# Softmax normalization deferred past the value product: denominators for four head groups collected, inverted, broadcast through DRAM and applied to the attention output

A Trainium2 kernel in Tile, reviewed for correctness before it was run.

## The reference

~~~python
import numpy as np
import jax
import jax.numpy as jnp
def _softmax(x, axis=-1):
    return jax.nn.softmax(x, axis=axis)
def _gelu(x):
    return jax.nn.gelu(x, approximate=True)
def _silu(x):
    return jax.nn.silu(x)
def _sigmoid(x):
    return jax.nn.sigmoid(x)
def _layernorm(x, axis=-1, eps=1e-05):
    m = jnp.mean(x, axis=axis, keepdims=True)
    v = jnp.var(x, axis=axis, keepdims=True)
    return (x - m) / jnp.sqrt(v + eps)
def _scatter_add(tgt, idx, src, axis=0):
    return tgt.at[idx].add(src)
def _segment_sum(src, seg, n):
    return jax.ops.segment_sum(src, seg, n)
kernel_name = 'mk_xattn_seq_d1_seqx_r4_d89dcf'
def setup_inputs(seed: int=0):
    np.random.seed(seed)
    _w = jnp.asarray
    def _rec_inputs():
        import jax
        import jax.numpy as jnp
        _rk = jax.random.key(seed)
        x = -0.000125 + 0.9999 * jax.random.normal(jax.random.fold_in(_rk, 1), (8, 256, 1024), jnp.float32)
        _lenS = 256 - jax.random.randint(jax.random.fold_in(_rk, 7), (8,), 0, max(1, 256 // 4) + 1, jnp.int32)
        _lenS2 = 256 - jax.random.randint(jax.random.fold_in(_rk, 8), (8,), 0, max(1, 256 // 4) + 1, jnp.int32)
        _ctx_4096P = jax.random.normal(jax.random.fold_in(_rk, 11), (8, 16, 1024), jnp.float32)
        _ctx_4096c = jax.random.dirichlet(jax.random.fold_in(_rk, 511), 0.3 * jnp.ones((16,), jnp.float32), (8, 256))
        _ctx_4096t = jnp.einsum('bsk,bkd->bsd', _ctx_4096c, _ctx_4096P)
        _ctx_4096t = _ctx_4096t * jax.lax.rsqrt(jnp.mean(jnp.square(_ctx_4096t)) + 1e-12) * 0.953939
        ctx_4096 = 0.000227908 + 0.99994 * (_ctx_4096t + 0.3 * jax.random.normal(jax.random.fold_in(_rk, 611), (8, 256, 1024), jnp.float32))
        _validS = jnp.arange(256)[None, :] < _lenS[:, None]
        _validS2 = jnp.arange(256)[None, :] < _lenS2[:, None]
        _causal = jnp.tril(jnp.ones((256, 256), dtype=bool))
        mask_BxS2_bf1 = jnp.ones((8, 256), dtype=bool)
        return (x, ctx_4096, mask_BxS2_bf1)
    x, ctx_4096, mask_BxS2_bf1 = _rec_inputs()
    def _L0_xattn_setup():
        import jax, jax.numpy as jnp
        import numpy as np
        HIDDEN = 1024
        HEADS = 32
        HEAD_DIM = HIDDEN // HEADS
        LN_EPS = 1e-05
        def _split_heads(x):
            B, S, _ = x.shape
            return x.reshape(B, S, HEADS, HEAD_DIM).transpose(0, 2, 1, 3)
        key = jax.random.key(seed)
        ks = jax.random.split(key, 7)
        B, S, SLOTS = (2, 1024, 128)
        hidden_states = jax.random.normal(ks[0], (B, S, HIDDEN), dtype=jnp.float32)
        memory_keys = jax.random.normal(ks[1], (B, SLOTS, HIDDEN), dtype=jnp.float32)
        memory_values = jax.random.normal(ks[2], (B, SLOTS, HIDDEN), dtype=jnp.float32)
        attention_mask = jnp.ones((B, SLOTS), dtype=jnp.bool_)
        Wq = jax.random.normal(ks[3], (HIDDEN, HIDDEN), dtype=jnp.float32) / np.sqrt(HIDDEN)
        Wout = jax.random.normal(ks[4], (HIDDEN, HIDDEN), dtype=jnp.float32) / np.sqrt(HIDDEN)
        ln_gamma = jnp.ones((HIDDEN,), dtype=jnp.float32)
        ln_beta = jnp.zeros((HIDDEN,), dtype=jnp.float32)
        return dict(hidden_states=hidden_states, memory_keys=memory_keys, memory_values=memory_values, attention_mask=attention_mask, Wq=Wq, Wout=Wout, ln_gamma=ln_gamma, ln_beta=ln_beta)
    _L0_xattn_all = _L0_xattn_setup()
    _L0_xattn_in = {k: v for k, v in _L0_xattn_all.items() if k in ('Wq', 'Wout', 'ln_gamma', 'ln_beta')}
    del _L0_xattn_all
    return {'x': x, 'ctx_4096': ctx_4096, 'mask_BxS2_bf1': mask_BxS2_bf1, 'L0_xattn_Wq': _L0_xattn_in['Wq'], 'L0_xattn_Wout': _L0_xattn_in['Wout'], 'L0_xattn_ln_gamma': _L0_xattn_in['ln_gamma'], 'L0_xattn_ln_beta': _L0_xattn_in['ln_beta']}
def reference(x, ctx_4096, mask_BxS2_bf1, L0_xattn_Wq, L0_xattn_Wout, L0_xattn_ln_gamma, L0_xattn_ln_beta):
    import jax
    import jax.numpy as jnp
    def _L0_xattn_ref(hidden_states, memory_keys, memory_values, attention_mask, Wq, Wout, ln_gamma, ln_beta):
        import jax, jax.numpy as jnp
        import numpy as np
        HIDDEN = 1024
        HEADS = 32
        HEAD_DIM = HIDDEN // HEADS
        LN_EPS = 1e-05
        def _split_heads(x):
            B, S, _ = x.shape
            return x.reshape(B, S, HEADS, HEAD_DIM).transpose(0, 2, 1, 3)
        residual = hidden_states
        mu = jnp.mean(hidden_states, axis=-1, keepdims=True)
        var = jnp.var(hidden_states, axis=-1, keepdims=True)
        x = (hidden_states - mu) * jax.lax.rsqrt(var + LN_EPS) * ln_gamma + ln_beta
        Q = _split_heads(x @ Wq.T)
        K = _split_heads(memory_keys)
        V = _split_heads(memory_values)
        scale = HEAD_DIM ** (-0.5)
        scores = jnp.einsum('bhsd,bhtd->bhst', Q, K) * scale
        mask = attention_mask[:, None, None, :]
        scores = jnp.where(mask, scores, -jnp.inf)
        probs = jax.nn.softmax(scores, axis=-1)
        attn = jnp.einsum('bhst,bhtd->bhsd', probs, V)
        B, _, S, _ = attn.shape
        attn = attn.transpose(0, 2, 1, 3).reshape(B, S, HIDDEN)
        out = attn @ Wout.T
        return residual + out
    x = _L0_xattn_ref(x, ctx_4096, ctx_4096, mask_BxS2_bf1, L0_xattn_Wq, L0_xattn_Wout, L0_xattn_ln_gamma, L0_xattn_ln_beta)
    return x
_drawn_inputs = setup_inputs
def setup_inputs(seed=0):
    import zlib
    import numpy as np
    out = dict(_drawn_inputs(seed))
    spreads = {'L0_xattn_ln_gamma': (1.0, 0.2), 'L0_xattn_ln_beta': (0.0, 0.362)}
    factors = {}
    for name, (base, spread) in spreads.items():
        noise = np.random.default_rng([zlib.crc32(name.encode()), seed]).standard_normal(out[name].shape)
        drawn = base * np.exp(spread * noise) if base else spread * noise
        out[name] = jnp.asarray(drawn.astype(out[name].dtype))
    for name, factor in factors.items():
        out[name] = (out[name] * factor).astype(out[name].dtype)
    return out
~~~

## The kernel before

This version passed the check below.

~~~python
import math
from contextlib import ExitStack
from functools import partial
import concourse.bass as bass
import concourse.tile as tile
from concourse import mybir
from concourse.bass import ds, ts
from concourse.masks import make_identity
from concourse._compat import with_exitstack
F32 = mybir.dt.float32
U8 = mybir.dt.uint8
AF = mybir.ActivationFunctionType
ALU = mybir.AluOpType
P = 128
HEADS = 32
LN_EPS = 1e-5
MASKED = 3.0e38
NO_SCORE = 1.0e38
@with_exitstack
def xattn_kernel(
    ctx: ExitStack,
    tc: tile.TileContext,
    x: bass.AP,
    kv: bass.AP,
    mask: bass.AP,
    wq_: bass.AP,
    woT: bass.AP,
    gamma_beta: bass.AP,
    out: bass.AP,
):
    nc = tc.nc
    B, S, D = x.shape
    T = mask.shape[2]
    HD = D // HEADS
    NC = D // P
    NQ = NC
    NH = P // HD
    NS = S // P
    NT = T // P
    NO = D // 512
    K = 32
    NA = P // K
    NI = T // (2 * K)
    assert NH == 4 and NS == 2 and NT == 2 and S == 256 and T == 256 and NA == 4
    NEG_SCALE = -1.0 / math.sqrt(HD)
    N = B * NQ
    const = ctx.enter_context(tc.tile_pool(name="const", bufs=1))
    xp = ctx.enter_context(tc.tile_pool(name="xp", bufs=2))
    rp = ctx.enter_context(tc.tile_pool(name="rp", bufs=4))
    lnp = ctx.enter_context(tc.tile_pool(name="lnp", bufs=2))
    kp = ctx.enter_context(tc.tile_pool(name="kp", bufs=2))
    vp = ctx.enter_context(tc.tile_pool(name="vp", bufs=2))
    atp = ctx.enter_context(tc.tile_pool(name="atp", bufs=3))
    ep = ctx.enter_context(tc.tile_pool(name="ep", bufs=4))
    ptp = ctx.enter_context(tc.tile_pool(name="ptp", bufs=3))
    asp = ctx.enter_context(tc.tile_pool(name="asp", bufs=3))
    up = ctx.enter_context(tc.tile_pool(name="up", bufs=1))
    sm = ctx.enter_context(tc.tile_pool(name="sm", bufs=8))
    dram = ctx.enter_context(tc.tile_pool(name="dram", bufs=1, space=bass.MemoryType.DRAM))
    PS = bass.MemoryType.PSUM
    ps_s = ctx.enter_context(tc.tile_pool(name="ps_s", bufs=4, space=PS))
    ps_v = ctx.enter_context(tc.tile_pool(name="ps_v", bufs=2, space=PS))
    ps_q = ctx.enter_context(tc.tile_pool(name="ps_q", bufs=1, space=PS))
    ps_o = ctx.enter_context(tc.tile_pool(name="ps_o", bufs=1, space=PS))
    NK = D // P // 2
    ring = const.tile([P, NK, NK, P], F32, tag="ring", name="ring")
    ident = ring[:, 0, 0, :]
    make_identity(nc, ident)
    mhalf = const.tile([P, NS], F32, tag="mhalf", name="mhalf")
    nc.gpsimd.memset(mhalf, -0.5)
    ctx.enter_context(tc.manual_schedule())
    busy = ps_s.tile([P, P], F32, tag="sc", name="busy")
    for _ in range(32):
        nc.tensor.transpose(busy, ident, ident)
    xs, ks, vs, rs = {}, {}, {}, {}
    def load_x(b, s, h=None):
        if b not in xs:
            xs[b] = xp.tile([P, NS, D], F32, tag="x", name=f"x_{b}")
        cols = ds(0, D) if h is None else ts(h, 512)
        nc.sync.dma_start(xs[b][:, s, cols], x[b, ts(s, P), cols])
    def load_k(n):
        b, g = divmod(n, NQ)
        ks[n] = kp.tile([P, 2, T], F32, tag="k", name=f"k_{n}")
        nc.sync.dma_start(
            ks[n], kv[b, g // 2, :, : 2 * T].rearrange("p (g t) -> p g t", g=2)
        )
    def load_v(n):
        b, g = divmod(n, NQ)
        vs[n] = vp.tile([P, NI, 2 * P], F32, tag="v", name=f"v_{n}")
        nc.sync.dma_start(
            vs[n], kv[b, g // 2, :, 2 * T :].rearrange("p (i v) -> p i v", i=NI)
        )
    def load_res(b, s, h):
        rs[b, s, h] = rp.tile([P, 512], F32, tag="r", name=f"r_{b}_{s}_{h}")
        nc.sync.dma_start(rs[b, s, h], x[b, ts(s, P), ts(h, 512)])
    gb = const.tile([P, 2 * NC], F32, tag="gb", name="gb")
    gam, bet = gb[:, :NC], gb[:, NC:]
    gs = const.tile([P, NC], F32, tag="gs", name="gs")
    qa = const.tile([P, NQ, S + 1], F32, tag="qa", name="qa")
    wq = const.tile([P, NC, NC, P], F32, tag="wq", name="wq")
    sums_x = const.tile([P, 2, NK, NA, K], F32, tag="sx", name="sx")
    kept = {
        name: dram.tile([P, NK, NK * P], F32, tag=name, name=f"kept_{name}")
        for name in ("T1", "B11", "T3")
    }
    wo = const.tile([P, 7, NK, 512], F32, tag="wo", name="wo")
    B11, B21, B22, T1, T2, T3, T4 = range(7)
    B12 = T1
    def load_wq(o):
        nc.sync.dma_start(wq[:, o], wq_[o])
    def load_wo(which, pair):
        k, h = {B11: (0, 0), B21: (1, 0), B12: (0, 1), B22: (1, 1)}[which]
        rows = woT[ds((NK * k + 2 * pair) * P, 2 * P), ts(h, 512)]
        nc.sync.dma_start(
            wo[:, which, ts(pair, 2)], rows.rearrange("(c p) q -> p c q", c=2)
        )
    def sum_wo(which, c):
        a, b, op = {
            T3: (B22, B12, ALU.subtract), T2: (T3, B11, ALU.add),
            T4: (B21, T2, ALU.subtract), T1: (B12, B11, ALU.subtract),
        }[which]
        nc.gpsimd.tensor_tensor(wo[:, which, c], wo[:, a, c], wo[:, b, c], op)
    mks = {}
    def load_mask(b):
        mk = sm.tile([P, 2, T], U8, tag="mk", name=f"mk_{b}", bufs=1)
        nc.sync.dma_start(mk, mask[:, b : b + 2].to_broadcast([P, 2, T]))
        mks[b], mks[b + 1] = mk[:, 0], mk[:, 1]
    nc.scalar.activation(gs[:, :NS], mhalf, AF.Exp)
    nc.scalar.dma_start(gb, gamma_beta)
    load_x(0, 0, 0)
    load_x(0, 0, 1)
    load_x(0, 1)
    load_wq(0)
    load_k(0)
    load_mask(0)
    load_x(1, 0)
    load_wq(1)
    load_x(1, 1)
    for o in range(2, 5):
        load_wq(o)
    load_k(2)
    load_v(0)
    for o in range(5, 8):
        load_wq(o)
    for which, pair in ((B12, 0), (B22, 0), (B11, 0), (B12, 1), (B22, 1), (B11, 1)):
        load_wo(which, pair)
    xnTs, mvs, rstds = {}, {}, {}
    sts = {}
    def ln_stats(b, s, parts=range(3), later=None):
        if s == 0 and 0 in parts:
            mvs[b] = sm.tile([P, NS, 2], F32, tag="mv", name=f"mv_{b}", bufs=2)
            rstds[b] = sm.tile([P, NS], F32, tag="rstd", name=f"rstd_{b}", bufs=2)
        if 0 in parts:
            sts[b, s] = sm.tile([P, 2, 6], F32, tag="st", name=f"st_{b}_{s}", bufs=2)
        for h in range(2):
            if h in parts:
                nc.vector.bn_stats(sts[b, s][:, h, :], xs[b][:, s, ts(h, 512)])
        if 2 not in parts:
            return
        nc.vector.bn_aggr(mvs[b][:, s, :], sts[b, s].rearrange("p h k -> p (h k)"))
        ve = sm.tile([P, 1], F32, tag="ve", name=f"ve_{b}_{s}", bufs=2)
        nc.vector.tensor_scalar(ve, mvs[b][:, s, 1:2], LN_EPS, None, ALU.add)
        def pow_():
            nc.gpsimd.tensor_tensor(rstds[b][:, s : s + 1], ve, mhalf[:, :1], ALU.pow)
        if later is None:
            pow_()
        else:
            later.append(pow_)
    def ln_norm(b, s, engine):
        if engine is nc.scalar:
            shift = sm.tile([P, 1], F32, tag="shift", name=f"shift_{b}_{s}", bufs=2)
            nc.gpsimd.tensor_scalar(
                shift, mvs[b][:, s, 0:1], rstds[b][:, s : s + 1], -1.0, ALU.mult, ALU.mult
            )
            engine.activation(
                xs[b][:, s, :], xs[b][:, s, :], AF.Identity,
                bias=shift, scale=rstds[b][:, s : s + 1],
            )
            return
        engine.tensor_scalar(
            xs[b][:, s, :], xs[b][:, s, :], mvs[b][:, s, 0:1], rstds[b][:, s : s + 1],
            ALU.subtract, ALU.mult,
        )
    xnT0 = lnp.tile([P, NC, S + 1], F32, tag="xnT", name="xnT_0")
    xnTs[0] = lambda c: xnT0[:, c, :]
    px0 = {}
    def transpose_x0(s, diag=None):
        pool, tag, k = (ps_v, "pv", NC // 2) if diag is None else (ps_s, "sc", 2)
        for g in range(NC // k):
            pt = pool.tile([P, k, P], F32, tag=tag, name=f"px0_{s}_{g}")
            for i in range(k):
                px0[s, k * g + i] = pt[:, i, :]
                chunk = xs[0][:, s, ts(k * g + i, P)]
                if diag is None:
                    nc.tensor.transpose(pt[:, i, :], chunk, ident)
                else:
                    nc.tensor.matmul(pt[:, i, :], chunk, diag, start=True, stop=True)
    def copy_x0(s, c, engine):
        to, pt = xnT0[:, c, ts(s, P)], px0[s, c]
        g, b = gam[:, c : c + 1], bet[:, c : c + 1]
        if engine is nc.scalar:
            nc.scalar.activation(to, pt, AF.Identity, bias=b, scale=g)
        else:
            nc.vector.tensor_scalar(to, pt, g, b, ALU.mult, ALU.add)
    def first_q(s, chunks=range(NC)):
        if s == 0:
            pqs[0] = ps_q.tile([P, 512], F32, tag="pq", name="pq_0")
        cols = ds(0, P) if s == 0 else ds(P, P + 1)
        for c in chunks:
            nc.tensor.matmul(
                pqs[0][:, cols], wq[:, 0, c, :], xnT0[:, c, cols],
                start=(c == chunks[0]), stop=(c == chunks[-1]),
            )
        nc.scalar.activation(qa[:, 0, cols], pqs[0][:, cols], AF.Copy, scale=NEG_SCALE)
    xes, px1 = {}, {}
    def transpose_x1(p):
        if p == 0:
            tile_ = lnp.tile([P, NC * (S + 1)], F32, tag="xnT", name="xnT_1")
            px1["to"] = tile_[:, : NC * S].rearrange("p (c t) -> p c t", c=NC)
            xnTs[1] = lambda c: px1["to"][:, c, :]
        pt = px1[p] = ps_v.tile([P, 2, S], F32, tag="pv", name=f"px1_{p}")
        for i in range(2):
            for s in range(NS):
                nc.tensor.transpose(pt[:, i, ts(s, P)], xs[1][:, s, ts(2 * p + i, P)], ident)
    def copy_x1(p):
        nc.scalar.copy(px1["to"][:, ts(p, 2), :], px1.pop(p))
    def blocks_x(b, s):
        if s == 0:
            xes[b] = xp.tile([P, NA, NC, NS, K], F32, tag="x", name=f"xe_{b}")
        nc.vector.transpose(
            xes[b][:, :, :, s, :],
            xs[b][:, s, :].rearrange("p (c q k) -> p q c k", c=NC, q=NA),
        )
    def move_x(b, part):
        if 0 in part:
            tile_ = lnp.tile([P, NC * (S + 1)], F32, tag="xnT", name=f"xnT_{b}")
            xnT = tile_[:, : NC * S].rearrange(
                "p (a c s k) -> p a c s k", a=NA, c=NC, s=NS
            )
            to_move[b] = xnT
            xnTs[b] = lambda c: xnT[:, :, c, :, :]
        for i in part:
            a, q = i % NA, (i + i // NA) % NA
            nc.sync.dma_start(to_move[b][ts(q, K), a], xes[b][ts(a, K), q])
    to_move, pqs = {}, {}
    def make_q(n, second=False, chunks=range(NC)):
        b, o = divmod(n, NQ)
        if chunks[0] == 0:
            if second:
                bank = ps_o.tile([P, 512], F32, tag="po", name=f"pq_{n}")
            else:
                bank = ps_q.tile([P, 512], F32, tag="pq", name=f"pq_{n}")
            pqs[n] = bank[:, : S + 1] if b == 0 else bank[:, :S]
        for c in chunks:
            nc.tensor.matmul(
                pqs[n], wq[:, o, c, :], xnTs[b](c), start=(c == 0), stop=(c == NC - 1),
            )
    def copy_q(n):
        b, o = divmod(n, NQ)
        if b == 0:
            nc.scalar.activation(qa[:, o], pqs.pop(n), AF.Copy, scale=NEG_SCALE)
        elif b == 1:
            nc.scalar.activation(
                qa[:, o, :S], pqs.pop(n), AF.Identity, bias=qa[:, o, S : S + 1],
            )
        else:
            nc.scalar.activation(
                qa[:, o, :S].rearrange("p (s a k) -> p a s k", s=NS, a=NA),
                pqs.pop(n).rearrange("p (a s k) -> p a s k", s=NS, a=NA),
                AF.Identity, bias=qa[:, o, S : S + 1],
            )
    def fold(o):
        nc.gpsimd.tensor_tensor(
            wq[:, o], wq[:, o], gs.unsqueeze(2).to_broadcast([P, NC, P]), ALU.mult
        )
    SPLIT = 2
    SOON, LATE = 0, NK
    W_AT = {"B12": (SOON, 0), "B22": (SOON, NK), "B11": (LATE, 0), "B21": (LATE, NK),
            "T2": (SOON, 0), "T4": (LATE, 0)}
    def weights(name, o):
        if name == "ring":
            return ring[:, o]
        first, k = W_AT[name]
        return wq[:, first + o, ds(k, NK)]
    def sum_wq(to, o):
        to, a, b = {
            "T1": ("ring", "B12", "B11"), "T2": ("T2", "B22", "ring"),
            "T3": ("ring", "T2", "B11"), "T4": ("T4", "B21", "T2"),
        }[to]
        nc.gpsimd.tensor_tensor(weights(to, o), weights(a, o), weights(b, o), ALU.subtract)
    def keep_wq(name, half):
        pair = ts(half, 2)
        if name in ("T1", "T3"):
            nc.sync.dma_start(kept[name][:, pair], ring[:, pair].rearrange("p o c q -> p o (c q)"))
        else:
            first, k = W_AT[name]
            nc.sync.dma_start(
                kept[name][:, pair].rearrange("p o (c q) -> p o c q", c=NK),
                wq[:, ds(first + 2 * half, 2), ds(k, NK)],
            )
    def load_ring(name, half):
        pair = ts(half, 2)
        nc.sync.dma_start(ring[:, pair].rearrange("p o c q -> p o (c q)"), kept[name][:, pair])
    Q_PRODUCTS = (
        ("S1", "ring", True), ("S4", "B22", False), ("A11", "ring", True), ("S2", "T2", False),
        ("S3", "ring", False), ("A22", "T4", False), ("A12", "B21", True),
    )
    def x_part(b, name):
        if name in ("S1", "S3"):
            return sums_x[:, 0]
        if name == "S2":
            return sums_x[:, 1]
        s, k = {"A11": (0, 0), "A12": (0, 1), "A21": (1, 0), "A22": (1, 1), "S4": (1, 0),
                "P1": (0, 0)}[name]
        return to_move[b][:, :, ts(k, NK), s, :].rearrange("p a c k -> p c a k")
    def sum_x(b, name):
        one, two, op = {
            "S1": ("A21", "A22", ALU.add), "S2": ("S1", "A11", ALU.subtract),
            "S4": ("A12", "S2", ALU.subtract), "S3": ("A22", "S2", ALU.subtract),
        }[name]
        nc.gpsimd.tensor_tensor(x_part(b, name), x_part(b, one), x_part(b, two), op)
    def query_product(b, p):
        name, which, begins = Q_PRODUCTS[p]
        if b == SPLIT and name == "A11":
            which = "B11"
        if begins:
            pqs[b] = ps_q.tile([P, NK, P], F32, tag="pq", name=f"pq_{b}_{name}")
        x_ = x_part(b, name)
        for o in range(NK):
            w = weights(which, o)
            for c in range(NK):
                nc.tensor.matmul(
                    pqs[b][:, o, :], w[:, c], x_[:, c], start=begins and o + c == 0,
                    stop=c == NK - 1, skip_group_check=True,
                )
    def copy_product(b, p):
        first, s = ((SOON, 1), (SOON, 0), (LATE, 0), (SOON, 0), (SOON, 1), (LATE, 1), (LATE, 0))[p]
        to = qa[:, first : first + NK, ts(s, P)]
        if p in (0, 1, 2, 5):
            for o in range(NK):
                nc.scalar.activation(
                    x_part(b, "P1")[:, o] if p == 2 else to[:, o],
                    pqs[b][:, o, :].rearrange("p (a k) -> p a k", a=NA) if p == 2 else pqs[b][:, o, :],
                    AF.Identity, bias=qa[:, first + o, S : S + 1],
                )
        elif p == 6:
            nc.vector.tensor_tensor(
                to.rearrange("p o (a k) -> p o a k", a=NA),
                pqs[b].rearrange("p o (a k) -> p o a k", a=NA), x_part(b, "P1"), ALU.add,
            )
        else:
            nc.vector.tensor_tensor(to, pqs[b], to, ALU.add)
    mbs, scs, pTs, pvs, ats, pos = {}, {}, {}, {}, {}, {}
    def mask_bias(b):
        mbs[b] = sm.tile([P, T], F32, tag="mb", name=f"mb_{b}", bufs=1)
        nc.vector.tensor_scalar(mbs[b], mks.pop(b), 1.0, -MASKED, ALU.subtract, ALU.mult)
    def scores(n, part=range(NS)):
        if 0 in part:
            scs[n] = [
                ps_s.tile([P, NS, T], F32, tag="sc", name=f"sc_{n}_{j}") for j in range(NH)
            ]
        for s in part:
            for j in range(NH):
                r = slice(j * HD, (j + 1) * HD)
                nc.tensor.matmul(
                    scs[n][j][:, s, :], qa[r, n % NQ, ts(s, P)], ks[n - n % 2][r, n % 2, :],
                    start=True, stop=True,
                )
    def softmax(*args):
        for _ in softmax_parts(*args):
            pass
    tails = []
    BY_ACT = range(1, 2 * NQ)
    BY_DVE = range(NQ, 2 * NQ)
    def softmax_parts(n, copies=(), ahead=(), between=(), hooks={}, fill=()):
        fill = list(fill)
        def fill_in():
            if fill:
                fill.pop(0)()
        pss = scs[n]
        pT = pTs[n] = ptp.tile([P, 2, NI, NH, NS, K], F32, tag="pT", name=f"pT_{n}")
        pc = asp.tile([P, NI, NH, NS, K], F32, tag="pc", name=f"pc_{n}")
        es, mns, dens = {}, {}, {}
        def exps(j, part=range(NS)):
            if 0 in part:
                es[j] = ep.tile([P, NS, T], F32, tag="e", name=f"e_{n}_{j}")
                mns[j] = sm.tile([P, NS], F32, tag="mn", name=f"mn_{n}_{j}")
                dens[j] = sm.tile([P, NS], F32, tag="den", name=f"den_{n}_{j}")
            e, mn, den = es[j], mns[j], dens[j]
            for s in part:
                nc.vector.tensor_tensor_reduce(
                    out=e[:, s, :], in0=pss[j][:, s, :], in1=mbs[n // NQ], scale=1.0,
                    scalar=NO_SCORE, op0=ALU.add, op1=ALU.min, accum_out=mn[:, s : s + 1],
                )
                nc.scalar.activation(
                    e[:, s, :], e[:, s, :], AF.Exp, bias=mn[:, s : s + 1], scale=-1.0,
                    accum_out=den[:, s : s + 1],
                )
        def normalize(j):
            rden = sm.tile([P, NS], F32, tag="rden", name=f"rden_{n}_{j}")
            nc.vector.reciprocal(rden, dens[j])
            for s in range(NS):
                if j == NH - 1 and n in BY_ACT:
                    nc.scalar.activation(
                        es[j][:, s, :], es[j][:, s, :], AF.Copy, scale=rden[:, s : s + 1]
                    )
                    continue
                engine = nc.vector if j == 1 and n in BY_DVE else nc.gpsimd
                engine.tensor_scalar(
                    es[j][:, s, :], es[j][:, s, :], rden[:, s : s + 1], 1.0,
                    ALU.mult, ALU.mult,
                )
        def blocks(j):
            nc.vector.transpose(
                pT[:, :, :, j, :, :].rearrange("p a i s k -> p (a i) s k"),
                es[j].rearrange("p s (b t) -> p b s t", t=K),
            )
        def aside(j):
            nc.scalar.copy(pc[:, :, ts(j, 2)], pT[:, 1, :, ts(j, 2)])
        if n == 0:
            for j in range(NH - 1):
                exps(j, (0,))
            yield
            exps(NH - 1, (0,))
            fill_in()
            yield
            for j in range(NH):
                exps(j, (1,))
            normalize(0)
            fill_in()
        else:
            exps(0)
            while tails:
                tails.pop()()
            for done in list(pvs):
                copy_at(done)
            exps(1)
            for hook in hooks.get("soon", ()):
                hook()
            exps(2)
            normalize(0)
            exps(3)
        if n <= NQ + 1:
            for copy in copies:
                copy()
        for hook in hooks.get(0, ()):
            hook()
        normalize(1)
        fill_in()
        if n in BY_DVE:
            normalize(2)
        blocks(0)
        for hook in hooks.get(1, ()):
            hook()
        if n not in BY_DVE:
            normalize(2)
        fill_in()
        if n in BY_ACT:
            normalize(3)
        blocks(1)
        aside(0)
        if n not in BY_ACT:
            normalize(3)
        fill_in()
        blocks(2)
        while fill:
            fill_in()
        if n > NQ + 1:
            for copy in copies:
                copy()
        def tail():
            blocks(3)
            aside(1)
            for r in range(2):
                nc.sync.dma_start(pT[ts(2 * r, K), 1], pT[ts(2 * r + 1, K), 0])
            for load in between:
                load()
            for r in range(2):
                nc.sync.dma_start(pT[ts(2 * r + 1, K), 0], pc[ts(2 * r, K)])
        for load in ahead:
            load()
        if n < NQ or n > N - NQ:
            tails.append(tail)
        else:
            tail()
        yield
    def values(n):
        pvs[n] = [
            ps_v.tile([P, 2, NS, K], F32, tag="pv", name=f"pv_{n}_{r}") for r in range(2)
        ]
        pT = pTs.pop(n)
        for i in range(NI):
            for j in range(NH):
                for r in range(2):
                    nc.tensor.matmul(
                        pvs[n][r][j * HD : (j + 1) * HD],
                        vs[n - n % 2][ts(r, 2 * K), i, ds(n % 2 * P + j * HD, HD)],
                        pT[ts(r, 2 * K), :, i, j, :, :],
                        start=(i == 0), stop=(i == NI - 1),
                    )
    def copy_at(n):
        b, c = divmod(n, NQ)
        k, c = divmod(c, NK)
        if c == 0:
            ats[b, k] = atp.tile([P, NK, NS, NA, K], F32, tag="at", name=f"at_{b}_{k}")
        for r, pv in enumerate(pvs.pop(n)):
            nc.scalar.copy(
                ats[b, k][:, c, :, ts(r, 2), :], pv.rearrange("p a s k -> p s a k")
            )
    PRODUCTS = (
        ("A11", B11, True), ("A12", B21, False), ("S2", T2, True), ("S3", T3, False),
        ("A22", T4, False), ("S1", T1, True), ("S4", B22, False),
    )
    P1_ASIDE = (0, 1, 2, 3, 4, 5)
    STEPS = ((0, 0, 0), (0, 7, 0), (0, 1, 2), (0, 2, 2), (0, 2, 1), (0, 1, 2), (0, 0, 3), (0, 1, 2),
             (0, 2, 0))
    ENDS = ((0, 0, 2), (0, 0, 5), (0, 0, 5)) + ((0, 0, 4),) * 4 + ((0, 0, 0),)
    ENDS_TO = {2: (0, 0), 3: (0, 1), 4: (1, 1), 5: (1, 0), 6: (1, 1), 7: (0, 1)}
    def steps_of(b):
        if b == B - 2:
            return ENDS
        return STEPS
    assert all(sum(map(sum, steps_of(b))) == len(PRODUCTS) * NK for b in range(B - 1))
    def operand(b, name):
        if name in ("S2", "S1"):
            return s2s[b]
        s, k = {"A11": (0, 0), "A12": (0, 1), "A21": (1, 0), "A22": (1, 1),
                "S3": (1, 0), "S4": (0, 1)}[name]
        return ats[b, k][:, :, s].rearrange("p c a k -> p c (a k)")
    def sum_at(b, name, c=slice(0, NK)):
        if name == "S2" and c.start == 0:
            s2s[b] = up.tile([P, NK, P], F32, tag="s2", name=f"s2_{b}")
        one, two, op = {
            "S3": ("A11", "A21", ALU.subtract), "S2": ("A22", "S3", ALU.subtract),
            "S1": ("S2", "A11", ALU.add), "S4": ("A12", "S2", ALU.subtract),
        }[name]
        nc.gpsimd.tensor_tensor(
            operand(b, name)[:, c], operand(b, one)[:, c], operand(b, two)[:, c], op
        )
    s2s, p1s, p1_pos = {}, {}, {}
    def product_steps(b, steps):
        for step in steps:
            p, c = divmod(step, NK)
            name, which, begins = PRODUCTS[p]
            begins = begins or b in P1_ASIDE and name == "A12"
            po = pos.get(b)
            if b == B - 2 and name in ("A12", "S2"):
                begins = name == "A12"
                if begins and c == 0:
                    po_q[0] = ps_q.tile([P, 512], F32, tag="pq", name=f"po_{b}_{name}")
                po = po_q[0] if begins else po
            elif b in P1_ASIDE and name == "A11":
                if c == 0:
                    p1_pos[b] = ps_q.tile([P, 512], F32, tag="pq", name=f"po_{b}_{name}")
                po = p1_pos[b]
            elif begins and c == 0:
                po = pos[b] = ps_o.tile([P, 512], F32, tag="po", name=f"po_{b}_{name}")
            nc.tensor.matmul(
                po, operand(b, name)[:, c], wo[:, which, c],
                start=begins and c == 0, stop=c == NK - 1,
                skip_group_check=not begins,
            )
    def keep_p1(b):
        p1s[b] = up.tile([P, 512], F32, tag="p1", name=f"p1_{b}")
        nc.scalar.copy(p1s[b], p1_pos.get(b) or pos[b])
    po_q, ends_kept = [None], {}
    def copy_po(b, i):
        if "tile" not in ends_kept:
            tile_ = lnp.tile([P, NC * (S + 1)], F32, tag="xnT", name="ends")
            ends_kept["tile"] = tile_[:, : 4 * 512].rearrange("p (i q) -> p i q", i=4)
        ends_kept[i] = ends_kept["tile"][:, i % 4]
        nc.scalar.copy(ends_kept[i], pos[b])
    def take_po_q(b):
        nc.vector.tensor_tensor(p1s[b], po_q[0], p1s[b], ALU.add)
        ends_kept[2] = p1s[b]
    def add_kept(b, i, s, h):
        r = rs[b, s, h]
        nc.gpsimd.tensor_tensor(r, r, ends_kept[i], ALU.add)
    def send(b, s, h):
        nc.sync.dma_start(out[b, ts(s, P), ts(h, 512)], rs.pop((b, s, h)))
    def add_p1(b, s, h):
        r = rs[b, s, h]
        nc.gpsimd.tensor_tensor(r, r, p1s[b], ALU.add)
    def take(b, s, h):
        r = rs[b, s, h]
        nc.vector.tensor_tensor(r, pos[b], r, ALU.add)
    def store(b, s, h, po=None):
        r = rs.pop((b, s, h))
        nc.vector.tensor_tensor(r, pos[b] if po is None else po, r, ALU.add)
        nc.sync.dma_start(out[b, ts(s, P), ts(h, 512)], r)
    end_sums = {"S1": ring[:, 0], "S2": ring[:, 1], "S4": ring[:, 2]}
    end_p1 = ring[:, 3].rearrange("p c q -> p (c q)")
    def end_operand(name):
        return end_sums[name] if name in end_sums else operand(B - 1, name)
    def end_sum(chunks, engine):
        for name, one, two, op in (
            ("S2", "A22", "S3", ALU.subtract), ("S1", "S2", "A11", ALU.add),
            ("S4", "A12", "S2", ALU.subtract),
        ):
            engine.tensor_tensor(
                end_operand(name)[:, chunks], end_operand(one)[:, chunks],
                end_operand(two)[:, chunks], op,
            )
    def end_steps(po, name, which, chunks, begins=(), cols=slice(0, 512)):
        for c in chunks:
            nc.tensor.matmul(
                po, end_operand(name)[:, c], wo[:, which, c, cols],
                start=c in begins, stop=True, skip_group_check=True,
            )
    def end_add(r, po):
        nc.vector.tensor_tensor(r, po, r, ALU.add)
    START = 3
    new_qs, halves, made = [], {}, START
    for n in range(N):
        k = 0 if n == NQ + 1 else min(1, NQ * SPLIT - made)
        if 1 <= n <= NQ and n % 2 == 0:
            made += 1
        new_qs.append(range(made, made + k))
        made += k
        if 1 <= n <= NQ:
            halves[n] = made if n % 2 else made - 2
    firsts = {NQ * (b - 1) + 2: b for b in range(SPLIT, B)}
    products = {n + p: (b, p) for n, b in firsts.items() for p in range(len(Q_PRODUCTS))}
    assert not any(n in products and new_qs[n] for n in range(N))
    loads, stats, norms, trans, moves, biases, masks = (
        {n: [] for n in range(N)} for _ in range(7)
    )
    for b in range(1, B):
        first = NQ * (b - 1) + 2
        if b == 1:
            when = dict(moves=())
        elif b == 2:
            when = dict(
                loads=(0, 1), stats=(2, 3), norms=(3, 4), trans=(4, 5),
                moves=tuple(5 + (i + 2) // 6 for i in range(16)),
            )
        else:
            when = dict(
                loads=(first - 12, first - 11) if b == SPLIT + 1 else (first - 13, first - 12),
                stats=(first - 10, first - 8) if b == SPLIT + 1 else (first - 11, first - 9),
                norms=(first - 8, first - 7), trans=(first - 7, first - 6),
                moves=tuple(first - 6 + (i + 2) // 6 for i in range(16)),
            )
        for table, key in (
            (loads, "loads"), (stats, "stats"), (norms, "norms"), (trans, "trans"),
        ):
            for i, n in enumerate(when.get(key, ())):
                assert n < first
                table[n].append((b, i))
        for n in range(N):
            part = [i for i, slot in enumerate(when["moves"]) if slot == n]
            if part:
                assert n < first - 1
                moves[n].append((b, part))
        biases[NQ * b - 2].append(b)
        if b % 2 == 0:
            masks[NQ * b - 7].append(b)
    sums = {n: [] for n in range(N)}
    for n, which, *chunks in (
        (0, T3, 0), (1, T3, 1), (2, T2, 0), (3, T2, 1), (4, T3, 2, 3), (5, T2, 2, 3),
        (6, T4, 0, 1), (8, T4, 2), (11, T4, 3),
    ):
        sums[n] += [partial(sum_wo, which, c) for c in chunks]
    sums[14].append(partial(sum_wo, T1, 3))
    for n, which, *chunks in (
        (6, "T1", 0), (7, "T1", 1, 2, 3), (8, "T2", 0), (10, "T2", 1, 2), (11, "T2", 3),
        (11, "T3", 0), (12, "T3", 1, 2), (13, "T3", 3), (13, "T4", 0), (14, "T4", 1, 2, 3),
    ):
        sums[n] += [partial(sum_wq, which, o) for o in chunks]
    for n, *chunks in (12, 0, 1), (13, 2):
        sums[n] += [partial(sum_wo, T1, c) for c in chunks]
    S3_SLOTS = [(b, NQ * b + {0: NQ, 1: NQ - 1}.get(b, NQ - 2)) for b in range(B)]
    away, rings = {n: [] for n in range(N)}, {n: [] for n in range(N)}
    for n, name, half in (
        (8, "T1", 0), (8, "T1", 1), (9, "B11", 0), (10, "B11", 1), (13, "T3", 0), (14, "T3", 1),
    ):
        away[n].append(partial(keep_wq, name, half))
    for n, b in firsts.items():
        for slots, name in (((n - 3, n - 2), "T1"), ((n, n), "B11"), ((n + 2, n + 2), "T3")):
            if b > SPLIT:
                for half, slot in enumerate(slots):
                    rings[slot].append(partial(load_ring, name, half))
    ln_stats(0, 0)
    x0 = xs[0][:, 0, :]
    mean = mvs[0][:, 0, 0:1]
    nc.vector.tensor_scalar(x0[:, :512], x0[:, :512], mean, None, ALU.subtract)
    diag = ring[:, 0, 1, :]
    nc.vector.tensor_scalar(diag, ident, rstds[0][:, 0:1], None, ALU.mult)
    nc.gpsimd.tensor_scalar(x0[:, 512:], x0[:, 512:], mean, 1.0, ALU.subtract, ALU.mult)
    ln_stats(0, 1)
    transpose_x0(0, diag)
    early, late = (0, 1, 2, 3, 6, 7), (4, 5)
    for c in early + late:
        copy_x0(0, c, nc.vector if c > 5 else nc.scalar)
    nc.gpsimd.tensor_copy(xnT0[:, :, S], bet)
    ln_norm(0, 1, nc.vector)
    first_q(0, early + late)
    mask_bias(0)
    transpose_x0(1)
    scores(0, (0,))
    for c in range(NC):
        copy_x0(1, c, nc.scalar if c < NC // 2 else nc.vector)
    first = softmax_parts(0, (partial(copy_q, 1), partial(copy_q, 2)), (), (), {}, [
        partial(ln_stats, 1, 0), partial(ln_stats, 1, 1),
        partial(ln_norm, 1, 0, nc.vector),
    ])
    next(first)
    first_q(1)
    make_q(1, second=True, chunks=range(2))
    next(first)
    scores(0, (1,))
    make_q(1, second=True, chunks=range(2, NC))
    make_q(2)
    for _ in first:
        pass
    ln_norm(1, 1, nc.vector)
    nc.gpsimd.tensor_scalar(gs, gam, NEG_SCALE, 1.0, ALU.mult, ALU.mult)
    for o in range(2):
        fold(o)
    steps, evacuations = {}, {n: [] for n in range(N + 1)}
    for b in range(B - 1):
        done, ends = 0, b == B - 2
        for i, counts in enumerate(steps_of(b)):
            n = NQ * (b + 1) + i
            for place, k in enumerate(counts):
                steps.setdefault((n, place), []).append((b, range(done, done + k)))
                done += k
        for i, *what in (
            ((2, keep_p1), (3, take_po_q), *((i, copy_po, i) for i in range(3, 8))) if ends else
            ((1, keep_p1), *(((2, add_p1, 0, 0),) if b else ()), (2, store, 0, 0), (3, take, 0, 1), (4, take, 1, 1), (6, store, 1, 0),
             (7, store, 1, 1), (8, store, 0, 1))
        ):
            evacuations[NQ * (b + 1) + i].append((what[0], b, *what[1:]))
    def project_steps(n, place):
        for one in steps.get((n, place), ()):
            product_steps(*one)
    for n in range(N):
        b, i = divmod(n - NQ, NQ)
        new_q = new_qs[n]
        between = []
        if n % 2 and n + 1 < N:
            between.append(partial(load_v, n + 1))
        elif n % 2 == 0 and n + 4 < N:
            between.append(partial(load_k, n + 4))
        ahead = rings[n]
        if n + 3 in firsts or n + 2 in firsts:
            between, ahead = between + ahead, []
        if b >= 0:
            if b == B - 2 and i - 1 in (5, 6):
                between.append(partial(send, b, *ENDS_TO[i - 1]))
            if i < 4:
                between.append(partial(load_res, b, *((0, 0), (0, 1), (1, 1), (1, 0))[i]))
        between += [partial(load_x, *args) for args in loads[n]]
        between += [partial(load_mask, one) for one in masks[n]]
        if n in (2, 4):
            between.append(partial(load_wo, B21, n // 2 - 1))
        if n == N - 4:
            again = xp.tile([P, NS, D], F32, tag="x", name="x_again")
            for s in range(NS):
                between.append(partial(nc.sync.dma_start, again[:, s, :], x[B - 1, ts(s, P), :]))
        if n + 1 < N:
            scores(n + 1)
        project_steps(n, 0)
        hooks, now, behind = {}, [], []
        for what, one, *args in evacuations[n]:
            if one == B - 2:
                now.append(partial(what, one, *args))
            else:
                place = 0 if i in (3, 4, 6) or i < 3 and what is not add_p1 else "soon" if i == 2 else 1
                hooks.setdefault(place, []).append(partial(what, one, *args))
        if n >= 2:
            values(n - 2)
        project_steps(n, 1)
        copies = [partial(copy_q, q) for q in new_q]
        if n in halves and n % 2 == 0:
            make_q(halves[n], second=True, chunks=range(NC // 2, NC))
            copies.insert(0, partial(copy_q, halves[n]))
        behind_p1 = new_q if i == 1 and b in P1_ASIDE else ()
        if behind_p1:
            copies = []
        else:
            for q in new_q:
                make_q(q)
        if n in products:
            query_product(*products[n])
            copies.append(partial(copy_product, *products[n]))
        for one in now:
            one()
        fill = []
        if n < 2:
            transpose_x1(2 * n)
            transpose_x1(2 * n + 1)
            fill = [partial(copy_x1, 2 * n), partial(copy_x1, 2 * n + 1)]
            if n == 1:
                hooks["soon"], fill = fill, []
        elif n <= NQ:
            fill = [partial(ln_stats, *args, parts=(i,)) for args in stats[n] for i in range(3)]
            fill += [partial(blocks_x, *args) for args in trans[n]]
        if n + 1 < N:
            softmax(n + 1, copies, ahead, between, hooks, fill)
            for q in behind_p1:
                make_q(q)
                copy_q(q)
        else:
            copy_at(n - 2)
            tails.pop()()
            for load in between:
                load()
        if b >= 0 and i == 1:
            sum_at(b, "S2", *((slice(NK - 1, NK),) if b == B - 2 else ()))
        later = []
        if n > NQ:
            for args in stats[n]:
                ln_stats(*args, later=later)
        for args in norms[n]:
            ln_norm(*args, nc.scalar)
        if n > NQ:
            for args in trans[n]:
                blocks_x(*args)
        for args in moves[n]:
            move_x(*args)
        for one in away[n]:
            one()
        for one in biases[n]:
            mask_bias(one)
        project_steps(n, 2)
        for one, slot in S3_SLOTS:
            if n == slot:
                sum_at(one, "S3")
        if b >= 0:
            for name in {2: ("S4",), 3 if b == B - 2 else 5: ("S1",)}.get(i, ()):
                sum_at(b, name)
            if i == 0 and b == B - 2:
                sum_at(b, "S2", slice(0, NK - 1))
        for slot, one in firsts.items():
            late = 1 if one == SPLIT else 0
            for name in {-2: ("S1", "S2"), -1: ("S4",)}.get(n - slot - late, ()) + {1: ("S3",)}.get(n - slot, ()):
                sum_x(one, name)
        if b == B - 2:
            if i > 2:
                add_kept(b, i, *ENDS_TO[i])
        elif b >= 0 and i in (3, 4, 5):
            add_p1(b, *{3: (0, 1), 4: (1, 1), 5: (1, 0)}[i])
        for one in later:
            one()
        if n in halves and n % 2:
            make_q(halves[n], second=True, chunks=range(NC // 2))
        if n + 2 < NQ:
            fold(n + 2)
        if b == 0 and i == 1:
            add_p1(0, 0, 0)
        for one in sums[n]:
            one()
        if N - NQ + 2 < n < N - 1:
            c = n - (N - NQ + 3)
            if c == 0:
                last = ps_q.tile([P, 512], F32, tag="pq", name="po_last")
            end_steps(last, "A11", B11, (c,), (0,))
    send(B - 2, *ENDS_TO[7])
    add_kept(B - 2, 2, *ENDS_TO[2])
    send(B - 2, *ENDS_TO[2])
    r00, r01, r10, r11 = (again[:, s, ts(h, 512)] for s in range(NS) for h in range(2))
    def end_store(s, h, cols=slice(0, 512)):
        nc.sync.dma_start(
            out[B - 1, ts(s, P), ds(512 * h + cols.start, cols.stop - cols.start)],
            again[:, s, ds(512 * h + cols.start, cols.stop - cols.start)],
        )
    nc.scalar.copy(end_p1, last)
    end_sum(slice(0, 2), nc.gpsimd)
    nc.gpsimd.tensor_tensor(r00, r00, end_p1, ALU.add)
    nc.gpsimd.tensor_tensor(r01, r01, end_p1, ALU.add)
    to_c11, to_c21, to_c22, to_c12 = (
        ps_s.tile([P, 512], F32, tag="sc", name=f"po_end_{i}") for i in range(4)
    )
    for c in range(2):
        end_steps(to_c11, "A12", B21, (c,), (0,))
        end_steps(to_c21, "A22", T4, (c,), (0,))
    values(N - 2)
    copy_at(N - 2)
    end_sum(slice(2, 3), nc.gpsimd)
    end_steps(last, "S3", T3, range(NK))
    end_add(r10, last)
    end_add(r11, last)
    s2t2 = ps_o.tile([P, 512], F32, tag="po", name="po_end_s2")
    end_steps(s2t2, "S2", T2, range(2), (0,))
    values(N - 1)
    copy_at(N - 1)
    end_sum(slice(3, 4), nc.vector)
    first_cols, last_cols = slice(0, 384), slice(384, 512)
    end_steps(to_c22, "S1", T1, range(2), (0,))
    end_steps(s2t2, "S2", T2, (2,))
    for r in (r01, r10, r11):
        end_add(r, s2t2)
    end_steps(to_c22, "S1", T1, (2,))
    end_steps(to_c11, "A12", B21, (2,))
    end_steps(to_c21, "A22", T4, (2,))
    end_steps(to_c22, "S2", T2, (3,))
    end_steps(to_c22, "S1", T1, (3,))
    end_add(r11, to_c22)
    end_store(1, 1)
    end_add(r01, to_c22)
    end_steps(to_c21, "A22", T4, (3,))
    end_steps(to_c21, "S2", T2, (3,))
    end_add(r10, to_c21)
    end_store(1, 0)
    end_steps(to_c11, "A12", B21, (3,))
    end_add(r00, to_c11)
    end_store(0, 0)
    for cols in (first_cols, last_cols):
        po = to_c12[:, cols] if cols.start == 0 else ps_v.tile([P, P], F32, tag="pv", name="po_end")
        end_steps(po, "S4", B22, range(NK), (0,), cols)
        end_add(r01[:, cols], po)
        end_store(0, 1, cols)
def kernel(x, ctx_4096, mask_BxS2_bf1, L0_xattn_Wq, L0_xattn_Wout, L0_xattn_ln_gamma, L0_xattn_ln_beta):
    import numpy as np
    import concourse.bacc as bacc
    from concourse.bass_utils import run_bass_kernel_spmd
    x = np.ascontiguousarray(x)
    v = np.ascontiguousarray(ctx_4096)
    B, T, D = v.shape
    order = np.arange(T).reshape(T // 64, 2, 32).transpose(1, 0, 2).reshape(T)
    keys = v.transpose(0, 2, 1)[:, :, order].reshape(B, D // 256, 2, P, T)
    keys = keys.transpose(0, 1, 3, 2, 4).reshape(B, D // 256, P, 2 * T)
    values = v.reshape(B, T // 64, 64, D // 256, 256).transpose(0, 3, 2, 1, 4)
    values = np.tile(values.reshape(B, D // 256, 64, 4 * T), (1, 1, 2, 1))
    arrays = {
        "x": x,
        "kv": np.concatenate([keys, values], axis=3),
        "mask": np.ascontiguousarray(np.asarray(mask_BxS2_bf1)[:, order]).view(np.uint8)[None],
        "wq": np.ascontiguousarray(
            np.asarray(L0_xattn_Wq).reshape(D // P, P, D // P, P).transpose(0, 3, 2, 1)
        ),
        "woT": np.ascontiguousarray(np.asarray(L0_xattn_Wout).T),
        "gamma_beta": np.concatenate(
            [np.asarray(a).reshape(-1, P).T for a in (L0_xattn_ln_gamma, L0_xattn_ln_beta)], axis=1
        ),
    }
    arrays = {f"in_{n}_dram": a for n, a in arrays.items()}
    nc = bacc.Bacc(
        "TRN2", target_bir_lowering=False, num_devices=1, dynamic_dma_scratch_size=1024
    )
    args = [
        nc.dram_tensor(n, a.shape, mybir.dt.from_np(a.dtype), kind="ExternalInput").ap()
        for n, a in arrays.items()
    ]
    args.append(nc.dram_tensor("out_0_dram", x.shape, F32, kind="ExternalOutput").ap())
    with tile.TileContext(nc) as tc:
        xattn_kernel(tc, *args)
    r = run_bass_kernel_spmd(nc, [arrays], core_ids=[0])
    return r.results[0]["out_0_dram"]
~~~

## The change

The kernel stops normalizing the exponentials before the value matmul and instead scales the much smaller attention output. The row sums of four consecutive head groups fill one [128, 32] tile. That tile is inverted once, block-transposed, sent to a DRAM tile and read back with a partition broadcast, so that each head's 32 output partitions hold the reciprocals of its queries. GpSimd then multiplies each `ats` chunk in place, and the last two groups are scaled while they leave PSUM.

~~~diff
--- before.py
+++ after.py
@@ -52,9 +52,10 @@
     vp = ctx.enter_context(tc.tile_pool(name="vp", bufs=2))
     atp = ctx.enter_context(tc.tile_pool(name="atp", bufs=3))
     ep = ctx.enter_context(tc.tile_pool(name="ep", bufs=4))
     ptp = ctx.enter_context(tc.tile_pool(name="ptp", bufs=3))
-    asp = ctx.enter_context(tc.tile_pool(name="asp", bufs=3))
+    asp = ctx.enter_context(tc.tile_pool(name="asp", bufs=2))
+    rbp = ctx.enter_context(tc.tile_pool(name="rbp", bufs=1))
     up = ctx.enter_context(tc.tile_pool(name="up", bufs=1))
     sm = ctx.enter_context(tc.tile_pool(name="sm", bufs=8))
     dram = ctx.enter_context(tc.tile_pool(name="dram", bufs=1, space=bass.MemoryType.DRAM))
     PS = bass.MemoryType.PSUM
@@ -350,8 +351,10 @@
             )
         else:
             nc.vector.tensor_tensor(to, pqs[b], to, ALU.add)
     mbs, scs, pTs, pvs, ats, pos = {}, {}, {}, {}, {}, {}
+    dens, rBs = {}, {}
+    sent = dram.tile([P, K], F32, tag="sent", name="sent_dens")
     def mask_bias(b):
         mbs[b] = sm.tile([P, T], F32, tag="mb", name=f"mb_{b}", bufs=1)
         nc.vector.tensor_scalar(mbs[b], mks.pop(b), 1.0, -MASKED, ALU.subtract, ALU.mult)
     def scores(n, part=range(NS)):
@@ -369,47 +372,47 @@
     def softmax(*args):
         for _ in softmax_parts(*args):
             pass
     tails = []
-    BY_ACT = range(1, 2 * NQ)
-    BY_DVE = range(NQ, 2 * NQ)
     def softmax_parts(n, copies=(), ahead=(), between=(), hooks={}, fill=()):
         fill = list(fill)
         def fill_in():
             if fill:
                 fill.pop(0)()
         pss = scs[n]
         pT = pTs[n] = ptp.tile([P, 2, NI, NH, NS, K], F32, tag="pT", name=f"pT_{n}")
         pc = asp.tile([P, NI, NH, NS, K], F32, tag="pc", name=f"pc_{n}")
-        es, mns, dens = {}, {}, {}
+        es, mns = {}, {}
+        h, quad = divmod(n, NK)
+        if quad == 0:
+            dens[h] = sm.tile([P, NH, NK, NS], F32, tag="den", name=f"den_{h}", bufs=2)
+        den = dens[h]
         def exps(j, part=range(NS)):
             if 0 in part:
                 es[j] = ep.tile([P, NS, T], F32, tag="e", name=f"e_{n}_{j}")
                 mns[j] = sm.tile([P, NS], F32, tag="mn", name=f"mn_{n}_{j}")
-                dens[j] = sm.tile([P, NS], F32, tag="den", name=f"den_{n}_{j}")
-            e, mn, den = es[j], mns[j], dens[j]
+            e, mn = es[j], mns[j]
             for s in part:
                 nc.vector.tensor_tensor_reduce(
                     out=e[:, s, :], in0=pss[j][:, s, :], in1=mbs[n // NQ], scale=1.0,
                     scalar=NO_SCORE, op0=ALU.add, op1=ALU.min, accum_out=mn[:, s : s + 1],
                 )
                 nc.scalar.activation(
                     e[:, s, :], e[:, s, :], AF.Exp, bias=mn[:, s : s + 1], scale=-1.0,
-                    accum_out=den[:, s : s + 1],
+                    accum_out=den[:, j, quad, s : s + 1],
                 )
-        def normalize(j):
-            rden = sm.tile([P, NS], F32, tag="rden", name=f"rden_{n}_{j}")
-            nc.vector.reciprocal(rden, dens[j])
-            for s in range(NS):
-                if j == NH - 1 and n in BY_ACT:
-                    nc.scalar.activation(
-                        es[j][:, s, :], es[j][:, s, :], AF.Copy, scale=rden[:, s : s + 1]
-                    )
-                    continue
-                engine = nc.vector if j == 1 and n in BY_DVE else nc.gpsimd
-                engine.tensor_scalar(
-                    es[j][:, s, :], es[j][:, s, :], rden[:, s : s + 1], 1.0,
-                    ALU.mult, ALU.mult,
+        def send_dens():
+            rden = sm.tile([P, K], F32, tag="rden", name=f"rden_{h}", bufs=1)
+            rdenT = sm.tile([P, K], F32, tag="rdenT", name=f"rdenT_{h}", bufs=1)
+            nc.vector.reciprocal(rden, den.rearrange("p j c s -> p (j c s)"))
+            nc.vector.transpose(rdenT, rden)
+            nc.sync.dma_start(sent, rdenT)
+            rBs[h] = rbp.tile([P, NA, NK, NS, K], F32, tag="rB", name=f"rB_{h}")
+            of = sent.rearrange("(a j i) k -> j a i k", a=NA, j=NH)
+            for j in range(NH):
+                nc.sync.dma_start(
+                    rBs[h][ts(j, HD)].rearrange("p a c s k -> p a (c s) k"),
+                    of[j : j + 1].to_broadcast([HD, NA, NK * NS, K]),
                 )
         def blocks(j):
             nc.vector.transpose(
                 pT[:, :, :, j, :, :].rearrange("p a i s k -> p (a i) s k"),
@@ -425,9 +428,8 @@
             fill_in()
             yield
             for j in range(NH):
                 exps(j, (1,))
-            normalize(0)
             fill_in()
         else:
             exps(0)
             while tails:
@@ -437,33 +439,25 @@
             exps(1)
             for hook in hooks.get("soon", ()):
                 hook()
             exps(2)
-            normalize(0)
             exps(3)
         if n <= NQ + 1:
             for copy in copies:
                 copy()
         for hook in hooks.get(0, ()):
             hook()
-        normalize(1)
         fill_in()
-        if n in BY_DVE:
-            normalize(2)
         blocks(0)
         for hook in hooks.get(1, ()):
             hook()
-        if n not in BY_DVE:
-            normalize(2)
         fill_in()
-        if n in BY_ACT:
-            normalize(3)
         blocks(1)
         aside(0)
-        if n not in BY_ACT:
-            normalize(3)
         fill_in()
         blocks(2)
+        if quad == NK - 1:
+            send_dens()
         while fill:
             fill_in()
         if n > NQ + 1:
             for copy in copies:
@@ -505,8 +499,20 @@
             ats[b, k] = atp.tile([P, NK, NS, NA, K], F32, tag="at", name=f"at_{b}_{k}")
         for r, pv in enumerate(pvs.pop(n)):
             nc.scalar.copy(
                 ats[b, k][:, c, :, ts(r, 2), :], pv.rearrange("p a s k -> p s a k")
+            )
+    def scale_at(n, engine):
+        h, c = divmod(n, NK)
+        at = ats[divmod(h, 2)][:, c]
+        engine.tensor_tensor(at, at, rBs[h][:, :, c].rearrange("p a s k -> p s a k"), ALU.mult)
+    def copy_at_scaled(n):
+        h, c = divmod(n, NK)
+        for r, pv in enumerate(pvs.pop(n)):
+            a = ts(r, 2)
+            nc.vector.tensor_tensor(
+                ats[divmod(h, 2)][:, c, :, a, :], pv.rearrange("p a s k -> p s a k"),
+                rBs[h][:, a, c].rearrange("p a s k -> p s a k"), ALU.mult,
             )
     PRODUCTS = (
         ("A11", B11, True), ("A12", B21, False), ("S2", T2, True), ("S3", T3, False),
         ("A22", T4, False), ("S1", T1, True), ("S4", B22, False),
@@ -805,8 +811,11 @@
             copy_at(n - 2)
             tails.pop()()
             for load in between:
                 load()
+        if n >= 2 and (n - 2) % NK:
+            for one in range(n - 3 if (n - 2) % NK == 1 else n - 2, n - 1):
+                scale_at(one, nc.gpsimd)
         if b >= 0 and i == 1:
             sum_at(b, "S2", *((slice(NK - 1, NK),) if b == B - 2 else ()))
         later = []
         if n > NQ:
@@ -854,9 +863,10 @@
         if N - NQ + 2 < n < N - 1:
             c = n - (N - NQ + 3)
             if c == 0:
                 last = ps_q.tile([P, 512], F32, tag="pq", name="po_last")
-            end_steps(last, "A11", B11, (c,), (0,))
+            for one in {0: (), 1: (0, 1)}.get(c, (c,)):
+                end_steps(last, "A11", B11, (one,), (0,))
     send(B - 2, *ENDS_TO[7])
     add_kept(B - 2, 2, *ENDS_TO[2])
     send(B - 2, *ENDS_TO[2])
     r00, r01, r10, r11 = (again[:, s, ts(h, 512)] for s in range(NS) for h in range(2))
@@ -875,17 +885,17 @@
     for c in range(2):
         end_steps(to_c11, "A12", B21, (c,), (0,))
         end_steps(to_c21, "A22", T4, (c,), (0,))
     values(N - 2)
-    copy_at(N - 2)
+    copy_at_scaled(N - 2)
     end_sum(slice(2, 3), nc.gpsimd)
     end_steps(last, "S3", T3, range(NK))
     end_add(r10, last)
     end_add(r11, last)
     s2t2 = ps_o.tile([P, 512], F32, tag="po", name="po_end_s2")
     end_steps(s2t2, "S2", T2, range(2), (0,))
     values(N - 1)
-    copy_at(N - 1)
+    copy_at_scaled(N - 1)
     end_sum(slice(3, 4), nc.vector)
     first_cols, last_cols = slice(0, 384), slice(384, 512)
     end_steps(to_c22, "S1", T1, range(2), (0,))
     end_steps(s2t2, "S2", T2, (2,))
~~~

## The check

The check is the build for the chip, then a run in the instruction-level simulator with its race detector on. The run must end, and the outputs must be finite and agree with the reference within bounds. The ways it can end:

A. it passes
B. a data race: two accesses to the same memory (SBUF, PSUM or DRAM) that nothing orders, a PSUM bank conflict among them
C. a semaphore race: a wait that different increments can meet, or an increment or clear that is not ordered with a wait and can change what the wait sees
D. deadlock or hang: instructions wait on each other for ever, whether the build finds the cycle, the simulator stops, or the run times out
E. NaN or inf turns up in an output or on the way
F. wrong values: finite, but they differ from the reference by more than the check allows
G. a read of memory that was never written or still holds another tile's data, or an access out of bounds
H. the build refuses the kernel: no space, an operand or instruction that the hardware rules do not allow, or a check of the builder such as low-precision accumulation
I. the chip stops the program with an error

## The review, before the run

**Layout of the reciprocals.** `den` is `[P, NH, NK, NS]`, which is 4·4·2 = 32 columns. The block transpose puts `(j c s)` of query block `a` on partition `32a + 8j + 2c + s`, with the query `k` along the free axis. `"(a j i) k -> j a i k"` reads this with i = 2c + s. `rBs[h][32j + d, a, c, s, k]` is therefore the reciprocal for head j, group 4h + c and query 128s + 32a + k.

In `pT`, after the two swap DMAs, index 0 or 1 on half r holds query block 2r or 2r + 1. `ats[..., s, a, k]` therefore names the same query. `scale_at` and `copy_at_scaled` both permute `p a s k -> p s a k`, which matches. The key `divmod(h, 2)` equals the (b, k) that `copy_at` uses.

**Scaled before use.** This place deserves the least trust, because a consumer written before `scale_at` would silently read unscaled data.
- Chunks c = 0 and 1 of `ats[b,k]` are scaled at step 8b+4k+3, c = 2 at +4 and c = 3 at +5. Each follows the `copy_at` of the same or an earlier step.
- `send_dens` for group h runs in step 4h+2. The first scale with it is in step 4h+3.
- `S3` runs at 8b+6 or later. `ats[b,0]` is complete at 8b+5.
- At i = 1, `(0, 7, 0)` uses A11 c0–3 and A12 c0–2. A12 c2 was scaled at i = 0. A12 c3 is used at i = 2.
- `sum_at(b, "S2")` at i = 1 stands just after the scale of c3. For `B - 2`, chunks 0–2 are summed at i = 0, after c2 is scaled.
- `ENDS` issues its steps in place 2, behind the scale.
- For the last batch, A11 c0 and c1 are scaled at step 59. `{0: (), 1: (0, 1)}` uses them at 60, then c2 at 61 (scaled at 60) and c3 at 62 (scaled at 61).
- Groups 60 and 61 are scaled at step 63, before `end_sum(slice(0, 2), ...)`. Groups 62 and 63 go through `copy_at_scaled` before their sums.

**Slots and deadlock.** `rB` has one slot. The last read of `rBs[h]` is `scale_at(4h+3)` at step 4h+5, and the next first write comes at step 4h+6. `den` has two slots, and `rden` and `rdenT` one each; all accesses to an old tile precede the next tile's first write. `pc` drops to two slots, but `pc[n-2]` is fully read before `aside(0)` of n, even with deferred tails. `last` is first written at step 60, after `take_po_q` at 59 has read the previous `pq` tile. Every wait points backward in program order.

**DRAM tile `sent`.** One write and four reads per h, over 16 values of h. The read after write is of the kind `kept` already relies on. The write after read is new here, but Tile records it from the access history, and each write covers the whole tile.

**Uninitialised data.** The reciprocal reads all 32 columns. All four j, both s and four quads are written before `blocks(2)` of quad 3, including n = 0 with its split `exps`. Four DMAs of 32 partitions × 1024 elements fill `rB`.

**Space.** By the Trainium skill's SBUF page a partition has 224 KiB, and the kernel reserves 1024 bytes for scratch, leaving about 223 KiB. The earlier version needs about 228192 with 32-byte padding. The change removes 4096 (`pc`) and adds 4096 (`rB`). The small tiles were 256 + 256 and are now 256 + 128 + 128. The total is unchanged and fits.

**Operand rules.** `copy_at_scaled` has one PSUM input. `scale_at` on GpSimd touches only SBUF. The DMAs neither cast nor accumulate, so the sync queue is allowed. The zero-step source follows the mask load, and its pattern reduces to three dimensions. No use of `BY_ACT` or `BY_DVE` remains.

**Numerics.** The row's largest score gives exp(0) = 1, so each sum is at least 1. Unnormalized fp32 products stay small.

Residual doubt lies in the builder's handling of a rearranged leading dimension on a DRAM tile, and in the new write after read on `sent`.

Chances: A 82, B 5, C 1, D 3, E 1, F 4, G 1, H 3, I 0.

Forecast: A

## The result

The version passed the check. It also gave the right result on a Trainium2 chip.

## Why

The change rests on one identity. The value product is linear in the exponentials, so dividing each query row by its sum can wait until after the matmul. It stays correct only if the right reciprocal reaches each element before anything reads it. The passing run and the chip run show that it does, and the code shows how.

**The index path.** `nc.vector.transpose(rdenT, rden)` puts the reciprocal for query block a, head j, quad c and half s on partition 32a + 8j + 2c + s. `"(a j i) k -> j a i k"` undoes exactly that, with i = 2c + s. The slice `rBs[h][ts(j, HD)]` matches the value matmul's output rows `j * HD`. If `den` were `[P, NK, NH, NS]`, filled at `den[:, quad, j]`, under the same read pattern, every access would stay in bounds but most heads would take the sums of other heads and groups (not run).

**Scale before use.** Groups 4h and 4h+1 are scaled at step 4h+3, group 4h+2 at 4h+4 and group 4h+3 at 4h+5. The tight place is the step with i = 1 after a batch. There `(0, 7, 0)` runs in place 1, which stands above `scale_at` in the loop body.
- Seven steps cover A11 c0–3 and A12 c0–2. A12 c2 was scaled one step earlier.
- A12 c3 is scaled later in that same body and used one step on.
- A count of 8 in that place would have read chunk 3 before it was written at all, since `copy_at` of that group stands in the softmax further down the same body. That is a read of unwritten memory or of an earlier tile's bytes, and it would have been one before the change too (not run).

The last batch got edits of its own. The old line used A11 c0 at step 59, c1 at 60, and so on. `{0: (), 1: (0, 1)}` moves chunk 0 to step 60. Since `scale_at` at step 59 already stands above `end_steps`, the old line would also have been right in code order. The move therefore looks like slack for GpSimd rather than a need. The endings of groups 62 and 63 do need `copy_at_scaled`, because no later loop step scales them.

**One slot for `rB`.** The last reader of `rBs[h]` is `scale_at(4h+3)` at step 4h+5. The next first write is in `send_dens` at step 4h+6, so the holder's last read stands before the waiter in code. Had that scale been placed below the softmax of step 4h+6, the new DMA would wait for a tile whose last reader comes after it (not run).

**`sent` in DRAM.** Each h makes one write and four reads. Both the read after write and the next write after read come from Tile's access history. By the Trainium skill's DMA page, sharing a queue would not order two DMAs, so this tracking is what the path depends on. The race detector found nothing.

**Space.** The pools add up to 228192 bytes per partition, which fits. `rB` costs 4096, and `asp` going from three slots to two pays for it. Keeping three would have gone over (not run). Two slots suffice for `pc`, because the tail that reads `pc` of one group is written before `aside(0)` of the next.

**Not settled.** No run shows the margin to the bound, the speed, or a row with every key masked. The input mask is `jnp.ones`. A fully masked row would have a zero sum, an infinite reciprocal and then NaN, as the reference itself gives (not run).

## On a chip

A simulator pass leaves open whether the broadcast reads of `sent` really see the landed data on silicon: by the Trainium skill's DMA page only the completion semaphore ensures that, not a shared queue. The chip run gave the right result, which answers it for that run; one result cannot exclude a rare timing, and nothing shown tests that.

## The review in hindsight

The forecast was right. The deciding step was the table of scale times set against consumers, above all "At i = 1, `(0, 7, 0)` uses A11 c0–3 and A12 c0–2", which counted the seven matmuls down to the chunk and found c3 used one step later, after its scale. The slot count for `rB`, last read at 4h+5 and next write at 4h+6, closed the deadlock suspicion, and the byte sum closed the space suspicion.

One sentence is too broad: "The row's largest score gives exp(0) = 1, so each sum is at least 1." With every key masked, the clamp at `NO_SCORE` makes the exponent 1e38 − 3e38, and the sum is 0. The claim holds here because `mask_BxS2_bf1` is all ones, and the review did not say so. "Every wait points backward in program order" is also stated more widely than the tiles it worked through.

## What to carry to other kernels

When a scaling moves to a later stage, list every consumer of the buffer with its step and its place in the loop body, and check chunk by chunk that the scaling is written above it. Dependency tracking orders accesses as written and will not notice a consumer that is written after the copy but before the scaling. When the factors travel through a transpose and a DRAM round trip, write the partition and free index out at each hop, and compare the last reader of each single-slot tile with the next first write.
